# A change to a kernel

A Trainium2 kernel in Tile for eight cores. Each change is traced through the code before it is run; then its result is given, and at the end why.

## The inputs

From the reference program:

~~~python
kernel_name = 'mk_seq_preln_d1_jaxref_r4_a8d051'
~~~

The reference program's inputs, by name, type and shape, before any split over the cores:

~~~text
L0_attn_x: bfloat16 [4, 2048, 256]
L0_attn_ln_g: bfloat16 [256]
L0_attn_ln_b: bfloat16 [256]
L0_attn_h1_w1: bfloat16 [256, 1024]
L0_attn_h1_b1: bfloat16 [1024]
L0_attn_h1_w2: bfloat16 [1024, 256]
L0_attn_h1_b2: bfloat16 [256]
L0_attn_h2_w1: bfloat16 [256, 1024]
L0_attn_h2_b1: bfloat16 [1024]
L0_attn_h2_w2: bfloat16 [1024, 256]
L0_attn_h2_b2: bfloat16 [256]
L0_attn_fm_w1: bfloat16 [256, 1024]
L0_attn_fm_b1: bfloat16 [1024]
L0_attn_fm_w2: bfloat16 [1024, 256]
L0_attn_fm_b2: bfloat16 [256]
L0_ffn_routing_W: bfloat16 [8, 256]
L0_ffn_expert_bias: bfloat16 [8]
L0_ffn_sW1: bfloat16 [256, 128]
L0_ffn_sb1: bfloat16 [128]
L0_ffn_sW2: bfloat16 [128, 256]
L0_ffn_sb2: bfloat16 [256]
L0_ffn_rW1: bfloat16 [8, 256, 128]
L0_ffn_rb1: bfloat16 [8, 128]
L0_ffn_rW2: bfloat16 [8, 128, 256]
L0_ffn_rb2: bfloat16 [8, 256]
~~~

## The kernel

This version passes the check below.

~~~python
import numpy as np
import concourse.tile as tile
from concourse import bass, mybir
from concourse.libnrt import PhysicalAddress, get_dma_mask_from_physical, logical_to_physical_core_id
F32 = mybir.dt.float32
BF16 = mybir.dt.bfloat16
ACTF = mybir.ActivationFunctionType
ALU = mybir.AluOpType
ENG = mybir.EngineType
GROUPS = [list(range(8))]
EPS = 1e-5
NODE = 128
PHYS = [[logical_to_physical_core_id(lg, par, trn_type="TRN2") for lg in range(NODE)] for par in range(2)]
LOGICAL = [{ph: lg for lg, ph in enumerate(m)} for m in PHYS]
def input_shard_spec():
    return {"L0_attn_x": (("core_a", "core_b"), "hbm", None)}
def point_to_point(tc, cc, sem, dst_of, src, target_of, ranks_of):
    for arm in tc.SwitchCoreId([ENG.Pool], n=4 * NODE):
        par = arm.node_id_4 & 1
        lg = LOGICAL[par][arm.pa.phys]
        rank = lg % 8
        phys = lambda r: PHYS[par][lg - rank + r]
        t = target_of(rank)
        if t is not None:
            pa = PhysicalAddress.from_phys(phys(t))
            cc.remote_dma(dst_of(rank), src, remote_sem=sem, pid=pa.pnc, routing_id=arm.pa.rid,
                          dma_engine_mask=get_dma_mask_from_physical(phys(rank), phys(t)))
        else:
            cc.wait_entry_barrier(synchronizes=[src])
        senders = ranks_of(rank)
        if senders:
            inc = sum(bin(get_dma_mask_from_physical(phys(s), phys(rank))).count("1") for s in senders)
            cc.wait_inc(sem, inc, acquire=[dst_of(s) for s in senders])
def kernel(tc, ins, outs):
    nc = tc.nc
    x_d = ins["L0_attn_x"].rearrange("a t d -> (a t) d")
    out_d = outs[0].rearrange("b s d -> (b s) d")
    D, DI, T, NT, C, NC = 256, 1024, 1024, 8, 512, 2
    TPC = C // 128
    g = lambda k: ins["L0_" + k][:]
    with (
        tc.sbuf_pool(name="const", bufs=1) as cp,
        tc.sbuf_pool(name="work", bufs=2) as wp,
        tc.psum_pool(name="psum", bufs=1) as pp,
        tc.manual_schedule(engines={ENG.PE, ENG.Activation}),
    ):
        x_sb = cp.tile([128, NT, D], BF16, name="x_sb")
        def load_x(lo, hi, eng=None):
            (eng or nc.sync).dma_start(out=x_sb[:, lo:hi, :],
                                       in_=x_d[128 * lo : 128 * hi, :].rearrange("(j p) d -> p j d", p=128))
        load_x(0, 2)
        load_x(2, 4)
        load_x(4, 8)
        rows_a = cp.tile([12, 128], BF16, name="rows_a")
        def load_row(eng, r, k, n):
            eng.dma_start(out=rows_a[r : r + n, :], in_=g(k).rearrange("(n p) -> n p", p=128))
        nc.scalar.preload_act_table_set("gelu_and_others")
        load_row(nc.scalar, 0, "attn_ln_g", 2)
        load_row(nc.scalar, 2, "attn_ln_b", 2)
        load_row(nc.gpsimd, 4, "attn_h2_b1", 8)
        def follow(inst, behind):
            tc.add_manual_dep(inst.ins, behind.ins.name, mybir.DependencyInfo(mybir.DependencyClass.NoSync, mybir.DependencyReason.DATA))
            return inst
        w1, w2 = {}, {}
        def load_w1(nm):
            w1[nm] = cp.tile([128, 2, DI], BF16, name=f"w1_{nm}")
            nc.sync.dma_start(out=w1[nm][:], in_=g(f"attn_{nm}_w1").rearrange("(k p) n -> p k n", p=128))
        def load_w2(nm):
            w2[nm] = cp.tile([128, 8, D], BF16, name=f"w2_{nm}")
            nc.sync.dma_start(out=w2[nm][:], in_=g(f"attn_{nm}_w2").rearrange("(k p) n -> p k n", p=128))
        warm = cp.tile([128, C], BF16, name="warm")
        nc.vector.memset(warm[:], 0.0)
        ident = cp.tile([128, 128], BF16, name="ident")
        nc.gpsimd.memset(ident[:], 1.0)
        nc.gpsimd.affine_select(out=ident[:], in_=ident[:], pattern=[[-1, 128]], compare_op=ALU.is_equal,
                                fill=0.0, base=0, channel_multiplier=1)
        mhalf = cp.tile([128, 8], F32, name="mhalf")
        nc.gpsimd.memset(mhalf[:], -0.5)
        def ps_misc(shape, dt, name):
            return pp.tile(shape, dt, name=name, tag="misc", bufs=2)
        def ps_l1(name):
            return pp.tile([128, C], F32, name=name, tag="l1", bufs=4)
        def ps_acc(name):
            return pp.tile([128, 2, D], F32, name=name, tag="acc", bufs=2)
        wps = ps_misc([128, C], F32, "wps")
        ca_ps = ps_misc([128, 12], BF16, "ca_ps")
        for i in range(10):
            nc.tensor.matmul(wps[:], lhsT=warm[:, 0:128], rhs=warm[:], start=True, stop=True)
            if i == 7:
                nc.tensor.transpose(ca_ps[:], rows_a[:], ident[0:12, 0:12])
        ca = cp.tile([128, 12], F32, name="ca")
        load_w1("h2")
        def bcast(nm, vec):
            t = cp.tile([128, D], BF16, name=nm)
            nc.sync.dma_start(out=t[:], in_=vec.unsqueeze(0).to_broadcast([128, D]))
            return t
        load_w2("h2")
        g_bc = bcast("g_bc", g("attn_ln_g"))
        b_bc = bcast("b_bc", g("attn_ln_b"))
        h2b2_bc = bcast("h2b2_bc", g("attn_h2_b2"))
        NB = 28
        rows = cp.tile([NB, 128], BF16, name="rows")
        ofs = {}
        r = 0
        for k, n in (("attn_h1_b1", 8), ("attn_h1_b2", 2), ("attn_fm_b1", 8), ("ffn_sb1", 1), ("ffn_rb1", 8)):
            v = g(k)
            if len(v.shape) == 1:
                v = v.rearrange("(n p) -> n p", p=128)
            nc.sync.dma_start(out=rows[r : r + n, :], in_=v)
            ofs[k] = r
            r += n
        NB_USED = r
        rw_rows = cp.tile([8, D], BF16, name="rw_rows")
        nc.sync.dma_start(out=rw_rows[:], in_=g("ffn_routing_W"))
        load_w1("h1")
        load_w2("h1")
        fmb2_bc = bcast("fmb2_bc", g("attn_fm_b2"))
        pid = nc.sync.partition_id()
        load_w1("fm")
        load_w2("fm")
        ew1 = cp.tile([128, 2, 9, 128], BF16, name="ew1")
        for k in range(2):
            nc.sync.dma_start(out=ew1[:, k, 0:8, :], in_=g("ffn_rW1")[:, 128 * k : 128 * k + 128, :].rearrange("e p h -> p e h"))
        nc.sync.dma_start(out=ew1[:, :, 8, :], in_=g("ffn_sW1").rearrange("(k p) h -> p k h", p=128))
        ew2 = cp.tile([128, 9, D], BF16, name="ew2")
        nc.sync.dma_start(out=ew2[:, 0:8, :], in_=g("ffn_rW2").rearrange("e p d -> p e d"))
        nc.sync.dma_start(out=ew2[:, 8, :], in_=g("ffn_sW2"))
        eb2 = cp.tile([128, D], BF16, name="eb2")
        dmask = cp.tile([128, 128], BF16, name="dmask")
        ebias = cp.tile([128, 8], BF16, name="ebias")
        nc.sync.dma_start(out=ebias[:], in_=g("ffn_expert_bias").unsqueeze(0).to_broadcast([128, 8]))
        cf_pad = [cp.tile([128, TPC, 128], BF16, name=f"cf_pad{c}") for c in range(NC)]
        S_in = cp.tile([128, 2 * D], BF16, name="S_in")
        PIECES = [(j, 1) for j in range(NT)]
        every = [cp.tile([128, 7, n * D], BF16, name=f"every{j}") for j, n in PIECES]
        def clear_buffers(behind):
            follow(nc.vector.memset(S_in[:], 0.0), behind)
            for t in cf_pad:
                follow(nc.vector.memset(t[:], 0.0), behind)
                nc.vector.memset(t[:, :, 8:9], 1.0)
        def late_constants(behind):
            follow(nc.gpsimd.memset(dmask[:], 1.0), behind)
            nc.gpsimd.affine_select(out=dmask[:], in_=dmask[:], pattern=[[1, 128]], compare_op=ALU.is_ge,
                                    fill=0.0, base=0, channel_multiplier=-1)
            follow(nc.gpsimd.memset(eb2[:], 0.0), behind)
            nc.sync.dma_start(out=eb2[0:8, :], in_=g("ffn_rb2"))
            nc.sync.dma_start(out=eb2[8:9, :], in_=g("ffn_sb2").unsqueeze(0))
        def mean_var(src, name):
            n = len(src)
            mv = wp.tile([128, n, 2], F32, name="mv_" + name)
            sts = []
            for s in src:
                sts.append(wp.tile([128, 6], F32, name="st_" + name, bufs=4))
                nc.vector.bn_stats(out=sts[-1][:], in_=s)
            for j in range(n):
                nc.vector.bn_aggr(out=mv[:, j, :], in_=sts[j][:])
            return mv
        def stats(src, name):
            n = len(src)
            mv = mean_var(src, name)
            rs = wp.tile([128, n], F32, name="rs_" + name)
            nc.vector.tensor_scalar(out=rs[:], in0=mv[:, :, 1], scalar1=EPS, scalar2=None, op0=ALU.add)
            pows.append(nc.gpsimd.tensor_tensor(out=rs[:], in0=rs[:], in1=mhalf[:, 0:n], op=ALU.pow))
            return mv, rs
        def norm(out, src, mean, rstd, eng=None):
            (eng or nc.vector).tensor_scalar(out=out, in0=src, scalar1=mean, scalar2=rstd, op0=ALU.subtract, op1=ALU.mult)
        evacs = []
        pows = []
        def transpose_cols(dst, src_tiles, lo, affine=False, on_act=()):
            w = 128 * len(src_tiles)
            for k in range(2):
                tp = ps_misc([128, C], BF16, "tp")
                for j, s in enumerate(src_tiles):
                    nc.tensor.transpose(tp[:, 128 * j : 128 * j + 128], s[:, 128 * k : 128 * k + 128], ident[:])
                o = dst[:, k, lo : lo + w]
                if k in on_act:
                    if affine:
                        nc.scalar.activation(out=o, in_=tp[:, 0:w], func=ACTF.Identity, scale=ca[:, k : k + 1], bias=ca[:, 2 + k : 3 + k])
                    else:
                        nc.scalar.copy(out=o, in_=tp[:, 0:w])
                elif affine:
                    evacs.append(nc.vector.tensor_scalar(out=o, in0=tp[:, 0:w], scalar1=ca[:, k : k + 1], scalar2=ca[:, 2 + k : 3 + k],
                                                         op0=ALU.mult, op1=ALU.add))
                else:
                    nc.vector.tensor_copy(out=o, in_=tp[:, 0:w])
        def keep_warm(n):
            ps = ps_l1("l1_w")
            for _ in range(n):
                nc.tensor.matmul(ps[:], lhsT=warm[:, 0:128], rhs=warm[:], start=True, stop=True)
        cols = cp.tile([128, NB], F32, name="cols")
        def col(k, i):
            if k == "attn_h2_b1":
                return ca[:, 4 + i : 5 + i]
            return cols[:, ofs[k] + i : ofs[k] + i + 1]
        def mlp_l1(nm, rhsT, c, h=None, lo=0, hi=C, hooks={}, ms=range(8)):
            if h is None:
                h = wp.tile([128, 9, C], BF16, name="h", bufs=3)
            for m in ms:
                ps = ps_l1("l1")
                for k in range(2):
                    nc.tensor.matmul(ps[:, lo:hi], lhsT=w1[nm][:, k, 128 * m : 128 * m + 128], rhs=rhsT[:, k, c * C + lo : c * C + hi],
                                     start=(k == 0), stop=(k == 1))
                nc.scalar.activation(out=h[:, m, lo:hi], in_=ps[:, lo:hi], func=ACTF.Gelu, bias=col(f"attn_{nm}_b1", m))
                if m in hooks:
                    hooks[m]()
            return h
        def l2_pair(h, wt, jj, evac, ks=range(8), pre=None, between=None):
            ps = ps_acc("acc")
            for q in range(2):
                i = 2 * jj + q
                first = True
                if pre is not None:
                    pre(ps[:, q, :], i)
                    first = False
                for k in ks:
                    nc.tensor.matmul(ps[:, q, :], lhsT=h[:, k, 128 * i : 128 * i + 128], rhs=wt[:, k, :], start=first, stop=(k == ks[-1]))
                    first = False
                if q == 0 and between is not None:
                    between()
            evac(jj, ps)
        def l2_quad(h, wt, evac, ks=range(8), hooks={}):
            pss = [ps_acc("accq") for _ in range(2)]
            for k in ks:
                for i in range(TPC):
                    nc.tensor.matmul(pss[i // 2][:, i % 2, :], lhsT=h[:, k, 128 * i : 128 * i + 128], rhs=wt[:, k, :],
                                     start=(k == ks[0] and i % 2 == 0), stop=(k == ks[-1]), skip_group_check=True)
                if k in hooks:
                    hooks[k]()
            for jj in range(2):
                evac(jj, pss[jj])
        xh = cp.tile([128, NT, D], BF16, name="xh")
        n_tok = cp.tile([128, NT, D], BF16, name="n_tok")
        nT = cp.tile([128, 2, T], BF16, name="nT")
        xhb = cp.tile([128, NT, D], BF16, name="xhb")
        base = cp.tile([128, NT, D], BF16, name="base")
        mvx = cp.tile([128, NT, 2], F32, name="mvx")
        zs = {}
        rsx = {}
        def first_stats(lo, hi):
            n = hi - lo
            sts = []
            for j in range(lo, hi):
                sts.append(wp.tile([128, 6], F32, name="st_x", bufs=4))
                nc.vector.bn_stats(out=sts[-1][:], in_=x_sb[:, j, :])
            for j in range(lo, hi):
                nc.vector.bn_aggr(out=mvx[:, j, :], in_=sts[j - lo][:])
            rs = wp.tile([128, n], F32, name=f"rs_first{lo}", bufs=1)
            nc.vector.tensor_scalar(out=rs[:], in0=mvx[:, lo:hi, 1], scalar1=1.0 + EPS, scalar2=EPS * EPS, op0=ALU.mult, op1=ALU.add)
            rsx[lo] = rs
            return nc.gpsimd.tensor_tensor(out=rs[:], in0=rs[:], in1=mhalf[:, 0:n], op=ALU.pow)
        def first_norm(lo, hi):
            for i, j in enumerate(range(lo, hi)):
                z = wp.tile([128, D], BF16, name="z", bufs=8)
                norm(z[:], x_sb[:, j, :], mvx[:, j, 0:1], rsx[lo][:, i : i + 1])
                zs[j] = z
        def first_T(lo, hi):
            transpose_cols(nT, [zs[j] for j in range(lo, hi)], 128 * lo, True, on_act=(1,))
        def n_tokens(behind):
            for j in range(NT):
                follow(nc.gpsimd.tensor_tensor(out=n_tok[:, j, :], in0=zs[j][:], in1=g_bc[:], op=ALU.mult), behind)
                nc.gpsimd.tensor_tensor(out=n_tok[:, j, :], in0=n_tok[:, j, :], in1=b_bc[:], op=ALU.add)
        rs_xh = cp.tile([128, NT], F32, name="rs_xh")
        def xh_pow():
            nc.vector.tensor_scalar(out=rs_xh[:], in0=mvx[:, :, 1], scalar1=EPS, scalar2=None, op0=ALU.add)
            nc.gpsimd.tensor_tensor(out=rs_xh[:], in0=rs_xh[:], in1=mhalf[:, 0:NT], op=ALU.pow)
        def xh_norm():
            for j in range(NT):
                norm(xh[:, j, :], x_sb[:, j, :], mvx[:, j, 0:1], rs_xh[:, j : j + 1])
        def residuals():
            for j in range(NT):
                nc.gpsimd.tensor_tensor(out=xhb[:, j, :], in0=xh[:, j, :], in1=b_bc[:], op=ALU.add)
            for j in range(NT):
                nc.gpsimd.tensor_tensor(out=base[:, j, :], in0=x_sb[:, j, :], in1=xh[:, j, :], op=ALU.add)
                nc.gpsimd.tensor_tensor(out=base[:, j, :], in0=base[:, j, :], in1=fmb2_bc[:], op=ALU.add)
        W2t = cp.tile([128, NT, D], BF16, name="W2t", tag="W2t_out")
        W2T = cp.tile([128, 2, T], BF16, name="W2T")
        W1T = cp.tile([128, 2, T], BF16, name="W1T")
        w2_done = []
        def w2_evac(c):
            def f(jj, ps):
                j = TPC * c + 2 * jj
                w2_done.append(nc.vector.tensor_tensor(out=W2t[:, j : j + 2, :], in0=ps[:], in1=h2b2_bc[:].unsqueeze(1).to_broadcast([128, 2, D]), op=ALU.add))
            return f
        P = [cp.tile([128, 2, D], F32, name=f"P{i}") for i in range(3)]
        S_tot = cp.tile([128, 2 * D], BF16, name="S_tot")
        def state(u):
            ps = ps_acc("acc_s")
            for k in range(2):
                for i in range(2):
                    j = 2 * u + i
                    nc.tensor.matmul(ps[:, k, :], lhsT=W2t[:, j, 128 * k : 128 * k + 128], rhs=n_tok[:, j, :],
                                     start=(i == 0), stop=(i == 1))
            if u == 0:
                nc.vector.tensor_copy(out=P[0][:], in_=ps[:])
            elif u < 3:
                nc.vector.tensor_tensor(out=P[u][:], in0=ps[:], in1=P[u - 1][:], op=ALU.add)
            else:
                nc.vector.tensor_tensor(out=S_tot[:].rearrange("p (a b) -> p a b", a=2), in0=ps[:], in1=P[2][:], op=ALU.add)
        def w1_l2(h, c):
            pss = [ps_acc("acc_w1")[:].rearrange("p a b -> p (a b)") for _ in range(2)]
            def mm(m, k):
                nc.tensor.matmul(pss[m], lhsT=w2["h1"][:, k, 128 * m : 128 * m + 128], rhs=h[:, k, 0:C], start=(k == 0), stop=(k == 7))
            def evac(m):
                o = W1T[:, m, c * C : (c + 1) * C]
                nc.scalar.activation(out=o, in_=pss[m], func=ACTF.Identity, bias=col("attn_h1_b2", m))
            for m, ks in ((0, range(0, 6)), (1, range(0, 4)), (0, range(6, 8)), (1, range(4, 8))):
                for k in ks:
                    mm(m, k)
            evac(0)
            evac(1)
        gt = cp.tile([128, NT, D], BF16, name="gt")
        uT = cp.tile([128, 2, T], BF16, name="uT")
        Sp = [cp.tile([128, 2, D], BF16, name=f"Sp{i}") for i in range(4)]
        def attn_scores(c):
            W3 = {}
            pss = [ps_l1("l1_w3") for _ in range(2)]
            for k in range(2):
                for u in range(2):
                    for i in range(2):
                        j, w = TPC * c + 2 * u + i, 256 - 128 * i
                        nc.tensor.matmul(pss[u][:, 256 * i : 256 * i + w], lhsT=W2T[:, k, 128 * j : 128 * j + 128], rhs=W1T[:, k, 128 * j : 128 * j + w],
                                         start=(k == 0 and i == 0), stop=(k == 1), skip_group_check=True)
            for u in range(2):
                t = wp.tile([128, 3, 128], BF16, name="W3s", bufs=4)
                p3 = pss[u][:, 0:384].rearrange("p (a b) -> p a b", a=3)
                nc.vector.tensor_tensor(out=t[:, 0::2, :], in0=p3[:, 0::2, :], in1=dmask[:].unsqueeze(1).to_broadcast([128, 2, 128]), op=ALU.mult)
                nc.scalar.copy(out=t[:, 1, :], in_=p3[:, 1, :])
                W3[u] = t
            return W3
        def attn_out(c, W3):
            for jj in range(TPC // 2):
                ps = ps_acc("acc_t")
                j = TPC * c + 2 * jj
                for q in range(2):
                    for k in range(2):
                        nc.tensor.matmul(ps[:, q, :], lhsT=W1T[:, k, 128 * (j + q) : 128 * (j + q) + 128], rhs=Sp[2 * c + jj][:, k, :],
                                         start=(q == 0 and k == 0), stop=False, skip_group_check=True)
                for q in range(2):
                    for s in range(q + 1):
                        m = 2 if s == 1 else q
                        nc.tensor.matmul(ps[:, q, :], lhsT=W3[jj][:, m, :], rhs=n_tok[:, j + s, :], start=False, stop=(s == q), skip_group_check=True)
                nc.scalar.activation(out=gt[:, TPC * c + 2 * jj : TPC * c + 2 * jj + 2, :], in_=ps[:], func=ACTF.Gelu)
        us = {}
        def chain1(c, jj):
            j = TPC * c + 2 * jj
            mv, rs = stats([gt[:, j + i, :] for i in range(2)], "t")
            x1 = wp.tile([128, 2, D], BF16, name="x1", bufs=4)
            yield
            for i in range(2):
                norm(x1[:, i, :], gt[:, j + i, :], mv[:, i, 0:1], rs[:, i : i + 1])
            nc.vector.tensor_tensor(out=x1[:], in0=x1[:], in1=g_bc[:].unsqueeze(1).to_broadcast([128, 2, D]), op=ALU.mult)
            yield
            nc.vector.tensor_tensor(out=x1[:], in0=x1[:], in1=xhb[:, j : j + 2, :], op=ALU.add)
            mv, rs = stats([x1[:, i, :] for i in range(2)], "x1")
            yield
            for i in range(2):
                u = wp.tile([128, D], BF16, name="u", bufs=8)
                norm(u[:], x1[:, i, :], mv[:, i, 0:1], rs[:, i : i + 1])
                us[j + i] = u
            yield
        x2 = cp.tile([128, NT, D], BF16, name="x2")
        xnT = cp.tile([128, 2, T], BF16, name="xnT")
        xs = {}
        def x2_evac(c, behind=None):
            def f(jj, ps):
                j = TPC * c + 2 * jj
                t = nc.vector.tensor_tensor(out=x2[:, j : j + 2, :], in0=ps[:], in1=base[:, j : j + 2, :], op=ALU.add)
                if behind is not None:
                    follow(t, behind)
            return f
        def chain2(c, jj):
            j = TPC * c + 2 * jj
            mv, rs = stats([x2[:, j + i, :] for i in range(2)], "x2")
            yield
            for i in range(2):
                t = wp.tile([128, D], BF16, name="xn", bufs=8)
                norm(t[:], x2[:, j + i, :], mv[:, i, 0:1], rs[:, i : i + 1])
                xs[j + i] = t
            yield
        rwT = cp.tile([128, 2, 8], BF16, name="rwT")
        def router(c):
            lp = ps_misc([128, TPC, 8], F32, "lp")
            for i in range(TPC):
                j = TPC * c + i
                for k in range(2):
                    nc.tensor.matmul(lp[:, i, :], lhsT=xnT[:, k, 128 * j : 128 * j + 128], rhs=rwT[:, k, :], start=(k == 0), stop=(k == 1))
            yield
            lg = wp.tile([128, TPC, 8], F32, name="lg")
            nc.vector.tensor_tensor(out=lg[:], in0=lp[:], in1=ebias[:].unsqueeze(1).to_broadcast([128, TPC, 8]), op=ALU.add)
            sp = wp.tile([128, TPC, 8], F32, name="sp")
            nc.vector.tensor_scalar(out=sp[:], in0=lg[:], scalar1=20.0, scalar2=None, op0=ALU.min)
            nc.scalar.activation(out=sp[:], in_=sp[:], func=ACTF.Exp)
            nc.scalar.activation(out=sp[:], in_=sp[:], func=ACTF.Ln, bias=1.0)
            yield
            nc.vector.scalar_tensor_tensor(out=sp[:], in0=sp[:], scalar=2.0 ** -64, in1=lg[:], op0=ALU.max, op1=ALU.max)
            nc.scalar.activation(out=sp[:], in_=sp[:], func=ACTF.Ln)
            act = wp.tile([128, TPC, 8], F32, name="act")
            nc.scalar.activation(out=act[:], in_=sp[:], func=ACTF.Exp, scale=0.5)
            yield
            m8 = wp.tile([128, TPC, 8], F32, name="m8")
            rep = wp.tile([128, TPC, 8], F32, name="rep")
            for i in range(TPC):
                nc.vector.max(out=m8[:, i, :], in_=lg[:, i, :])
            nc.vector.memset(m8[:, :, 2:8], -3.0e38)
            yield
            for i in range(TPC):
                nc.vector.match_replace(out=rep[:, i, :], in_to_replace=m8[:, i, :], in_values=lg[:, i, :], imm_value=-3.2e38)
            nc.vector.tensor_tensor(out=rep[:], in0=rep[:], in1=lg[:], op=ALU.not_equal)
            yield
            cfp = cf_pad[c][:].rearrange("p i (q e) -> p i q e", q=4)[:, :, :, 0:8]
            nc.vector.tensor_tensor(out=cfp, in0=act[:].unsqueeze(2).to_broadcast([128, TPC, 4, 8]),
                                    in1=rep[:].unsqueeze(2).to_broadcast([128, TPC, 4, 8]), op=ALU.mult)
            yield
        def router_T(c):
            cp_ps = ps_misc([128, C], BF16, "cp_ps")
            for i in range(TPC):
                nc.tensor.transpose(cp_ps[:, 128 * i : 128 * i + 128], cf_pad[c][:, i, :], ident[:])
            cfT = wp.tile([128, C], BF16, name="cfT")
            nc.vector.tensor_copy(out=cfT[:], in_=cp_ps[:])
            return cfT
        EXPERTS = [8] + list(range(8))
        def moe_l1(c, e, silus, lo=0, hi=C):
            ps = ps_l1("l1_e")
            w = hi - lo
            for k in range(2):
                nc.tensor.matmul(ps[:, 0:w], lhsT=ew1[:, k, e, :], rhs=xnT[:, k, c * C + lo : c * C + hi], start=(k == 0), stop=(k == 1))
            b = col("ffn_sb1", 0) if e == 8 else col("ffn_rb1", e)
            nc.scalar.activation(out=silus[:, e, :], in_=ps[:, 0:w], func=ACTF.Silu, bias=b)
        bcs = {}
        def spread(cfT, half, *es):
            for e in es:
                bc = wp.tile([128, C // 2], BF16, name="bc", bufs=12)
                nc.vector.stream_shuffle(out=bc[:].bitcast(F32), in_=cfT[:, C // 2 * half : C // 2 * half + C // 2].bitcast(F32), mask=[e] * 32)
                bcs[e] = bc
        def weigh(h, *es, eng=None):
            for e in es:
                (eng or nc.vector).tensor_tensor(out=h[:, e, :], in0=h[:, e, :], in1=bcs[e][:], op=ALU.mult)
        out_sb = cp.tile([128, NT, D], BF16, name="out_sb", tag="W2t_out")
        out_v = out_d.rearrange("(r j p) d -> p r j d", r=8, p=128)
        def gather(cc, piece):
            j, n = PIECES[piece]
            point_to_point(tc, cc, cc.sems[1 + piece], lambda r: every[piece][:, r - 1, :],
                           out_sb[:, j : j + n, :].rearrange("p a b -> p (a b)"),
                           lambda r: 0 if r else None, lambda r: range(1, 8) if r == 0 else ())
            with tc.If(pid == 0):
                for q in range(n):
                    nc.sync.dma_start(out=out_v[:, 0, j + q, :], in_=out_sb[:, j + q, :])
                    nc.sync.dma_start(out=out_v[:, 1:8, j + q, :], in_=every[piece][:, :, q * D : (q + 1) * D])
        def moe_out(j, n, ps):
            nc.vector.tensor_tensor(out=out_sb[:, j : j + n, :], in0=ps, in1=x2[:, j : j + n, :], op=ALU.add)
        with tc.manual_schedule(engines={ENG.DVE, ENG.Pool}):
            first_stats(0, 2)
            first_stats(2, 4)
            first_norm(0, 2)
            nc.vector.tensor_copy(out=ca[:], in_=ca_ps[:])
            first_norm(2, 4)
            first_T(0, 4)
            first_stats(4, 6)
            last_pow = first_stats(6, 8)
            first_norm(4, 6)
            first_norm(6, 8)
            xh_pow()
            h2 = [mlp_l1("h2", nT, 0, hooks={6: lambda: first_T(4, 8)})]
            xh_norm()
        n_tokens(last_pow)
        clear_buffers(evacs[-1])
        late_constants(last_pow)
        h2.append(mlp_l1("h2", nT, 1))
        cols_ps = ps_misc([128, NB], BF16, "cols_ps")
        nc.tensor.transpose(cols_ps[:, 0:NB_USED], rows[0:NB_USED, :], ident[0:NB_USED, 0:NB_USED])
        nc.vector.tensor_copy(out=cols[:, 0:NB_USED], in_=cols_ps[:, 0:NB_USED])
        rwT_ps = ps_misc([128, 2, 8], BF16, "rwT_ps")
        for k in range(2):
            nc.tensor.transpose(rwT_ps[:, k, :], rw_rows[:, 128 * k : 128 * k + 128], ident[0:8, 0:8])
        nc.vector.tensor_copy(out=rwT[:], in_=rwT_ps[:])
        for jj in range(2):
            l2_pair(h2[0], w2["h2"], jj, w2_evac(0))
        h1 = [mlp_l1("h1", nT, 0)]
        for jj in range(2):
            l2_pair(h2[1], w2["h2"], jj, w2_evac(1))
        W2T_half = lambda lo: transpose_cols(W2T, [W2t[:, j, :] for j in range(lo, lo + 2)], 128 * lo, on_act=(0, 1))
        for u in range(4):
            state(u)
            if u < 3:
                W2T_half(2 * u)
        with tc.collective(replica_groups=GROUPS, shared_outs=[S_in[:]] + [e[:] for e in every], sems=1 + len(PIECES)) as cc:
            point_to_point(tc, cc, cc.sems[0], lambda r: S_in[:], S_tot[:],
                           lambda r: r + 1 if r % 2 == 0 else None, lambda r: (r - 1,) if r % 2 else ())
            w1_l2(h1[0], 0)
            W2T_half(6)
            residuals()
            W3a = attn_scores(0)
            nc.vector.tensor_copy(out=Sp[0][:].rearrange("p a b -> p (a b)"), in_=S_in[:])
            for u in range(3):
                nc.vector.tensor_tensor(out=Sp[u + 1][:], in0=S_in[:].rearrange("p (a b) -> p a b", a=2), in1=P[u][:], op=ALU.add)
            attn_out(0, W3a)
            h1.append(mlp_l1("h1", nT, 1))
            w1_l2(h1[1], 1)
            for jj in range(2):
                for _ in chain1(0, jj):
                    pass
            uT_of = lambda j: transpose_cols(uT, [us[j + i] for i in range(2)], 128 * j, True, on_act=(1,))
            uT_of(0)
            W3b = attn_scores(1)
            uT_of(2)
            attn_out(1, W3b)
            xnT_of = lambda c, on_act: transpose_cols(xnT, [xs[j] for j in range(TPC * c, TPC * c + TPC)], C * c, on_act=on_act)
            with tc.manual_schedule(engines={ENG.DVE, ENG.Pool}):
                hf = [mlp_l1("fm", uT, 0)]
                c0, c1 = chain1(1, 0), chain1(1, 1)
                for step in (c0, c1, c0, c0, c1, c0, c1):
                    next(step)
                def first_half():
                    uT_of(4)
                    next(c1)
                pa = []
                l2_quad(hf[0], w2["fm"], lambda jj, ps: pa.append(ps), hooks={3: first_half})
                H = C // 2
                hb = wp.tile([128, 9, C], BF16, name="h", bufs=3)
                fm_b = lambda half, ms: mlp_l1("fm", uT, 1, h=hb, lo=H * half, hi=H * half + H, ms=ms)
                x0, x1 = chain2(0, 0), chain2(0, 1)
                x2_evac(0)(0, pa[0])
                next(x0)
                fm_b(0, range(4))
                uT_of(6)
                fm_b(0, range(4, 8))
                x2_evac(0)(1, pa[1])
                next(x1)
                next(x0)
                next(x1)
                fm_b(1, range(4))
                ps = ps_acc("acc")
                def fm_l2(i, ks):
                    for k in ks:
                        nc.tensor.matmul(ps[:, i, :], lhsT=hb[:, k, 128 * i : 128 * i + 128], rhs=w2["fm"][:, k, :], start=(k == 0 and i == 0), stop=(k == 7), skip_group_check=True)
                fm_l2(0, range(4))
                fm_b(1, (4, 5))
                fm_l2(0, range(4, 8))
                fm_b(1, (6, 7))
                nc.scalar.preload_act_table_set("natural_log_exp_and_others")
                xnT_of(0, ())
                fm_l2(1, range(8))
                ra = router(0)
                next(ra)
                next(ra)
                x2_evac(1)(0, ps)
                next(ra)
                y0, y1 = chain2(1, 0), chain2(1, 1)
                next(y0)
                next(ra)
                next(ra)
                l2_pair(hb, w2["fm"], 1, x2_evac(1))
                next(ra)
                next(y0)
                hA = wp.tile([128, 9, C], BF16, name="h", bufs=3)
                hB = [wp.tile([128, 9, H], BF16, name="h_half", bufs=2) for _ in range(2)]
                hA_half = [hA[:, :, H * u : H * u + H] for u in range(2)]
                cfT = [None, None]
                for e in EXPERTS[0:4]:
                    moe_l1(0, e, hA)
                next(y1)
                cfT[0] = router_T(0)
                for e in EXPERTS[4:9]:
                    moe_l1(0, e, hA)
                spread(cfT[0], 0, 0, 1, 2)
                weigh(hA_half[0], 1, eng=nc.gpsimd)
                next(y1)
                weigh(hA_half[0], 0, 2)
                spread(cfT[0], 0, 3, 4)
                weigh(hA_half[0], 3, eng=nc.gpsimd)
                xnT_of(1, ())
                weigh(hA_half[0], 4)
                nc.scalar.preload_act_table_set("natural_log_exp_and_others")
                def moe_bias(c, ps, i, start):
                    nc.tensor.matmul(ps, lhsT=cfT[c][:, 128 * i : 128 * i + 128], rhs=eb2[:], start=start, stop=False, skip_group_check=True)
                def moe_mm(ps, jj, es):
                    for e in es:
                        for q in range(2):
                            i = 2 * jj + q
                            nc.tensor.matmul(ps[:, q, :], lhsT=hA[:, e, 128 * i : 128 * i + 128], rhs=ew2[:, e, :],
                                             start=(e == 8 and q == 0), stop=(e == 7), skip_group_check=True)
                        if e == 8:
                            for q in range(2):
                                moe_bias(0, ps[:, q, :], 2 * jj + q, False)
                def moe_pair_out(ps, jj):
                    for q in range(2):
                        moe_out(2 * jj + q, 1, ps[:, q : q + 1, :])
                        gather(cc, 2 * jj + q)
                pm = ps_acc("acc_m")
                moe_mm(pm, 0, (8,))
                rb = router(1)
                next(rb)
                next(rb)
                spread(cfT[0], 0, 5, 6, 7)
                weigh(hA_half[0], 6, 7)
                weigh(hA_half[0], 5, eng=nc.gpsimd)
                moe_mm(pm, 0, range(0, 8))
                lo_l1 = lambda n0, n1: [moe_l1(1, e, hB[0], 0, H) for e in EXPERTS[n0:n1]]
                next(rb)
                next(rb)
                next(rb)
                next(rb)
                moe_pair_out(pm, 0)
                lo_l1(0, 4)
                cfT[1] = router_T(1)
                spread(cfT[0], 1, 0, 1, 2, 3)
                weigh(hA_half[1], 0, 2)
                weigh(hA_half[1], 1, 3, eng=nc.gpsimd)
                spread(cfT[0], 1, 4, 5, 6, 7)
                weigh(hA_half[1], 4, 6, 7)
                weigh(hA_half[1], 5, eng=nc.gpsimd)
                pm = ps_acc("acc_m")
                moe_mm(pm, 1, (8, 0))
                lo_l1(4, 6)
                moe_mm(pm, 1, (1, 2, 3))
                lo_l1(6, 8)
                moe_mm(pm, 1, (4, 5, 6, 7))
                lo_l1(8, 9)
                spread(cfT[1], 0, 0, 1, 2, 3)
                weigh(hB[0], 1, eng=nc.gpsimd)
                weigh(hB[0], 0, 2)
                moe_pair_out(pm, 1)
                weigh(hB[0], 3)
                spread(cfT[1], 0, 4, 5, 6, 7)
                weigh(hB[0], 4, 5, 6, 7)
                def out_tile(i):
                    ps = ps_acc("acc_f")
                    moe_bias(1, ps[:, 0, :], i, True)
                    for e in EXPERTS:
                        nc.tensor.matmul(ps[:, 0, :], lhsT=hB[i // 2][:, e, 128 * (i % 2) : 128 * (i % 2) + 128], rhs=ew2[:, e, :], start=False, stop=(e == EXPERTS[-1]), skip_group_check=True)
                    moe_out(TPC + i, 1, ps[:, 0:1, :])
                    gather(cc, TPC + i)
                hi_l1 = lambda n0, n1: [moe_l1(1, e, hB[1], H, C) for e in EXPERTS[n0:n1]]
                hi_l1(0, 4)
                spread(cfT[1], 1, 0, 1, 2, 3)
                weigh(hB[1], 0, 1)
                out_tile(0)
                hi_l1(4, 9)
                weigh(hB[1], 2)
                spread(cfT[1], 1, 4, 5, 6, 7)
                weigh(hB[1], 3, 4, 5, 6, 7)
                for i in range(1, TPC):
                    out_tile(i)
~~~

## The check

Each version is built for the chip and then run in the instruction-level simulator with its race detector on. The run must end, and the outputs must be finite and agree with the reference within bounds. A version can fail by a data race, a semaphore race, a deadlock, NaN or inf, wrong values, a read of memory that it has not written, or a refusal by the build. The simulator fills memory that was never written with NaN and refuses most reads of bytes that still belong to an earlier tile. Tile gives a tile its slot at its first write; tiles of one tag take their slots in the order in which the code first writes them, while other ready work may be reordered; a deadlock over slots is found when the kernel is built.

## Change 1, to the kernel above

~~~diff
--- before.py
+++ after.py
@@ -411,12 +411,12 @@
             nc.vector.tensor_tensor(out=cfp, in0=act[:].unsqueeze(2).to_broadcast([128, TPC, 4, 8]),
                                     in1=rep[:].unsqueeze(2).to_broadcast([128, TPC, 4, 8]), op=ALU.mult)
             yield
-        def router_T(c):
+        def router_T(c, on_act=False):
             cp_ps = ps_misc([128, C], BF16, "cp_ps")
             for i in range(TPC):
                 nc.tensor.transpose(cp_ps[:, 128 * i : 128 * i + 128], cf_pad[c][:, i, :], ident[:])
             cfT = wp.tile([128, C], BF16, name="cfT")
-            nc.vector.tensor_copy(out=cfT[:], in_=cp_ps[:])
+            (nc.scalar.copy if on_act else nc.vector.tensor_copy)(out=cfT[:], in_=cp_ps[:])
             return cfT
         EXPERTS = [8] + list(range(8))
         def moe_l1(c, e, silus, lo=0, hi=C):
@@ -591,38 +591,38 @@
                 rb = router(1)
                 next(rb)
                 next(rb)
-                spread(cfT[0], 0, 5, 6, 7)
+                spread(cfT[0], 0, 5, 6)
+                weigh(hA_half[0], 5, eng=nc.gpsimd)
+                next(rb)
+                spread(cfT[0], 0, 7)
                 weigh(hA_half[0], 6, 7)
-                weigh(hA_half[0], 5, eng=nc.gpsimd)
                 moe_mm(pm, 0, range(0, 8))
+                moe_pair_out(pm, 0)
                 lo_l1 = lambda n0, n1: [moe_l1(1, e, hB[0], 0, H) for e in EXPERTS[n0:n1]]
+                lo_l1(0, 4)
+                spread(cfT[0], 1, 0, 1, 2, 3)
+                weigh(hA_half[1], 1, 3, eng=nc.gpsimd)
+                weigh(hA_half[1], 0, 2)
+                spread(cfT[0], 1, 4, 5, 6, 7)
+                weigh(hA_half[1], 5, eng=nc.gpsimd)
+                weigh(hA_half[1], 4, 6, 7)
                 next(rb)
                 next(rb)
                 next(rb)
-                next(rb)
-                moe_pair_out(pm, 0)
-                lo_l1(0, 4)
-                cfT[1] = router_T(1)
-                spread(cfT[0], 1, 0, 1, 2, 3)
-                weigh(hA_half[1], 0, 2)
-                weigh(hA_half[1], 1, 3, eng=nc.gpsimd)
-                spread(cfT[0], 1, 4, 5, 6, 7)
-                weigh(hA_half[1], 4, 6, 7)
-                weigh(hA_half[1], 5, eng=nc.gpsimd)
                 pm = ps_acc("acc_m")
-                moe_mm(pm, 1, (8, 0))
+                moe_mm(pm, 1, (8,))
                 lo_l1(4, 6)
-                moe_mm(pm, 1, (1, 2, 3))
-                lo_l1(6, 8)
-                moe_mm(pm, 1, (4, 5, 6, 7))
-                lo_l1(8, 9)
+                moe_mm(pm, 1, (0, 1, 2))
+                lo_l1(6, 9)
+                moe_mm(pm, 1, (3, 4, 5, 6, 7))
+                cfT[1] = router_T(1, on_act=True)
+                moe_pair_out(pm, 1)
                 spread(cfT[1], 0, 0, 1, 2, 3)
-                weigh(hB[0], 1, eng=nc.gpsimd)
+                weigh(hB[0], 1, 3, eng=nc.gpsimd)
                 weigh(hB[0], 0, 2)
-                moe_pair_out(pm, 1)
-                weigh(hB[0], 3)
                 spread(cfT[1], 0, 4, 5, 6, 7)
-                weigh(hB[0], 4, 5, 6, 7)
+                weigh(hB[0], 5, eng=nc.gpsimd)
+                weigh(hB[0], 4, 6, 7)
                 def out_tile(i):
                     ps = ps_acc("acc_f")
                     moe_bias(1, ps[:, 0, :], i, True)
@@ -633,11 +633,12 @@
                 hi_l1 = lambda n0, n1: [moe_l1(1, e, hB[1], H, C) for e in EXPERTS[n0:n1]]
                 hi_l1(0, 4)
                 spread(cfT[1], 1, 0, 1, 2, 3)
-                weigh(hB[1], 0, 1)
+                weigh(hB[1], 1, eng=nc.gpsimd)
+                weigh(hB[1], 0, 2)
                 out_tile(0)
                 hi_l1(4, 9)
-                weigh(hB[1], 2)
+                weigh(hB[1], 3, eng=nc.gpsimd)
                 spread(cfT[1], 1, 4, 5, 6, 7)
-                weigh(hB[1], 3, 4, 5, 6, 7)
+                weigh(hB[1], 4, 5, 6, 7)
                 for i in range(1, TPC):
                     out_tile(i)
~~~

### Trace

1. Hunks in the diff's order.
 - `router_T` gains `on_act`. The evacuation of `cp_ps` (tag misc, 2 banks) into `cfT` (wp, 2 slots) may be `nc.scalar.copy`.
 - Around `rb`: the spread of 5, 6, 7 is split, and the third `next(rb)` moves ahead of the spread of 7. `moe_pair_out(pm, 0)` moves ahead of router steps 4 to 6. `lo_l1(0, 4)` and the half-1 spreads and weighs also move ahead of those steps.
 - The second `pm` (tag acc, 2 banks) is filled in pieces (8), (0,1,2), (3..7). `lo_l1` is cut as 0:4, 4:6, 6:9. `router_T(1, on_act=True)` comes after the last piece. `moe_pair_out(pm, 1)` precedes the `cfT[1]` spreads.
 - Weighs of `hB[0]` and `hB[1]` are split differently between Vector and Pool. Tag bc (12 slots) and the names in `bcs` are touched.

2. Is `router_T`'s new copy legal? The source is a bf16 PSUM tile and the destination a bf16 SBUF tile. The Trainium skill's PSUM page lets ScalarE read PSUM in any dtype at element alignment. The call form `nc.scalar.copy(out=..., in_=...)` already appears in `transpose_cols` with a bf16 PSUM source. A bf16 value passed through fp32 and back keeps its value, so the `bitcast(F32)` in `spread` moves the same pairs. `router_T(0)` keeps the default. Legal.

3. Does the generator still run to its end before `cf_pad[1]` is read? `router` has six yields. The calls are two, then one, then three: six in all. The sixth writes `cfp`, and `router_T(1)` stands later in the code. The transposes therefore have a recorded writer, and the constant column 8 comes from `clear_buffers`. No seventh call exists, so no StopIteration arises.

4. Do the router's tiles survive the spread-out steps? `lg`, `sp`, `act`, `m8` and `rep` have 2 slots each, and only `router(0)` and `router(1)` use those tags. `act` is written in step 3, and step 6 reads it. Nothing displaces it.

5. Activation order. Step 2 queues Exp, Ln, and step 3 queues Ln, Exp. Both come before the first `lo_l1` Silu, as `next(rb)` number three precedes `lo_l1(0, 4)`. Step 3's Ln waits for a Vector op that follows `spread(cfT[0], 0, 5, 6)`. Those shuffles need `cfT[0]`, already made by Vector. No Activation instruction ahead of the Ln depends on anything Vector issues after it.

6. Half 0 of `hA`. The experts weighed before the hunk are 1, 0, 2, 3, 4. The hunk adds 5 on Pool, then 6 and 7 on Vector. `bcs[5]` and `bcs[6]` come from the first spread, `bcs[7]` from the second, each ahead of its use. `moe_mm(pm, 0, range(0, 8))` follows all eight.

7. `moe_pair_out(pm, 0)` precedes the rebinding `pm = ps_acc("acc_m")`, so the name is the right tile. Vector waits there for the PE's pair-0 matmuls. Those need weighs 5 on Pool and 6, 7 on Vector, all issued earlier. The first write of `out_sb` reuses the slot of `W2t`, whose readers are `state` and `W2T_half`, far earlier. This wait ends.

8. Could the earlier gathers block Pool for ever? On rank 0 `wait_inc` holds Pool until ranks 1 to 7 have sent that piece. Ranks 1 to 7 send without waiting for rank 0 in `gather`: `senders` is empty there. For their data, these sends need only their own `moe_out`. Pieces remain 0, 1, 2, 3, then 4 to 7, with `cc.sems[1 + piece]` distinct, so one increment cannot serve two waits. Pool's following weighs of 1 and 3 in `hA_half[1]` are merely later on rank 0.

9. Half 1 of `hA`. Spread 0..3, then Pool 1, 3 and Vector 0, 2. Spread 4..7, then Pool 5 and Vector 4, 6, 7. All eight experts are weighed once. The PE pieces are 8, then 0..2, then 3..7: nine experts, `start` only at e=8, q=0, `stop` at e=7. The start clears the bits of the whole bank, so q=1's first matmul overwrites. The bias uses `cfT[0]`. The order of terms changes nothing.

10. Slots of bc. Spread number n (from 0) needs a free slot, and one is free at the latest when the readers of spreads 0 to n−12 are done. Half 0 holds 0–7, half 1 holds 8–15, `hB[0]` 16–23, `hB[1]` 24–31. For spread 12 that means bc 0, and for 13 also bc 1, weighed on Pool before gather 0. For spread 17 it reaches bc 5, on Pool before gather 0 too. For spread 27 it reaches bc 15, and for 31 bc 19, the Pool weigh of `hB[0]` expert 3. That weigh sits behind gathers 2 and 3, whose `moe_out` precedes on Vector. Every awaited reader comes earlier than what it frees. No cycle.

11. Is a `bcs` name overwritten before use? `weigh(hB[1], 3, eng=nc.gpsimd)` stands before the spread of 4..7, and no other spread of 3 follows the half-1 one. `hB[0]` weighs 1, 3, 0, 2, 5, 4, 6, 7 all fall between their spreads and `hi_l1`. `hB[1]` weighs 1, 0, 2 come after `hi_l1(0, 4)`, which makes 8, 0, 1, 2. The weigh of 3 follows `hi_l1(4, 9)`. Each Silu row exists first.

12. PSUM slots. Tag acc: pm0, pm1, then acc_f four times. acc_f 0 waits for pm0's `moe_out`, acc_f 1 for pm1's, both issued earlier on Vector. Tag misc: the two `tp` of `xnT_of(1)`, then `lp`, then `cp_ps`. `cp_ps` waits for a `tp` that Vector copied already. Tag l1 of 4: each bank is freed by the Silu following its matmuls.

13. Cross-engine loop at `router_T(1)`: PE transposes wait for Vector step 6. Vector ahead of step 6 needs `lo_l1`? The half-1 weighs read only `hA` and the `bc` tiles spread from `cfT[0]`, so no. The Activation copy follows nine `lo_l1` Silus, which need PE matmuls issued before the transposes. Vector's `cfT[1]` spreads wait for the copy after `moe_pair_out(pm, 1)`, which needs the PE's pair 1. The order is acyclic.

14. Are new Pool writes ordered against PE reads? `hB[0]` row 3 or 5 written by Pool is read by `out_tile(0)` afterwards. These are plain accesses to tracked tiles, for which the semaphores are generated. Pool's operands are SBUF only, and each Pool product reads and writes the same partitions. The rule against PSUM on GpSimd is kept.

15. Weighing: no fault is found. The riskiest new access is `spread(cfT[1], 0, ...)` reading what Activation writes, after a late `router_T(1)`. It is closed by the sixth `next(rb)` preceding the transposes and by the tracked `cfT` tile. The forecast is a pass, with some doubt left for the gathers' unseen internals.

Verdict before the run: it passes the check (chance of passing: 92 in 100).

### Result

The version passed the check.

## Why change 1 passed

A near version read memory that it had not written, or went out of bounds:

~~~text
concourse.bass_interp.WorkerFailure: Worker process crashed during simulation: 1 (exit code 1), 2 (exit code 1), 3 (exit code 1), 4 (exit code 1), 5 (exit code 1), 6 (exit code 1), 7 (exit code 1), 8 (exit code 1)
Worker 1 raised RuntimeError: Attempt to read data for sbuf tensor h_half_1912 (id: 164) accessed memory that's uninitialized
(The other workers' errors are in this exception's `raised`, and on stderr.)
~~~

From that version to this one:

~~~diff
--- before.py
+++ after.py
@@ -634,8 +634,9 @@
                 hi_l1(0, 4)
                 spread(cfT[1], 1, 0, 1, 2, 3)
-                weigh(hB[1], 1, 3, eng=nc.gpsimd)
+                weigh(hB[1], 1, eng=nc.gpsimd)
                 weigh(hB[1], 0, 2)
                 out_tile(0)
                 hi_l1(4, 9)
+                weigh(hB[1], 3, eng=nc.gpsimd)
                 spread(cfT[1], 1, 4, 5, 6, 7)
                 weigh(hB[1], 4, 5, 6, 7)
~~~

The easiest place to break is the Pool weigh of expert 3 in `hB[1]`. `EXPERTS` is `[8] + list(range(8))`, so `hi_l1(0, 4)` makes rows 8, 0, 1 and 2 only. Row 3 is first written by the Silu inside `hi_l1(4, 9)`, which makes 3 to 7.

In this version `weigh(hB[1], 3, eng=nc.gpsimd)` stands after `hi_l1(4, 9)`. It also stands before the spread of 4 to 7, and its `bcs[3]` comes from `spread(cfT[1], 1, 0, 1, 2, 3)`. The row therefore has a writer before its reader.

The near version had `weigh(hB[1], 1, 3, eng=nc.gpsimd)` before `hi_l1(4, 9)`. Its message names `h_half_1912` as uninitialized. That is one of the two `h_half` tiles held in `hB`. The message names no row, but the lines that differ only move the Pool weigh of expert 3 in `hB[1]` behind `hi_l1(4, 9)`, so the unwritten memory is row 3 of `hB[1]`.

The rule comes from the code and the message: of the writes to a tracked tile, a read waits only for those that the code places before it.

The moved `router_T(1, on_act=True)` also holds, because the third, fourth, fifth and sixth `next(rb)` all precede it.

On a chip. No chip run of this version is shown, and a pass in the simulator leaves that open.

The trace in hindsight. Step 11 decided it: it lists 8, 0, 1, 2 for `hi_l1(0, 4)` and places the weigh of 3 after `hi_l1(4, 9)`, which is exactly what the near version broke.

Step 8 is false where it says "On rank 0 `wait_inc` holds Pool until ranks 1 to 7 have sent that piece" and that the next Pool weighs are "merely later on rank 0". By default `cc.wait_inc` only declares the count and holds no engine. Rank 0's later reads and writes of that `every` piece wait. Its conclusion of no hang stands.

Step 15 ranked the `cfT[1]` read as riskiest, although row 3 was nearer to failure. The pass settles its doubt about the gathers for the simulator.

To carry over. When weighs are moved between engines around a split expert loop, expand each slice of the expert list and check that every row weighed has already been produced by the slices placed before it.
